# A change to a kernel

A Trainium2 kernel in Tile for eight cores. Each change is traced through the code before it is run; then its result is given, and at the end why.

## The inputs

From the reference program:

~~~python
kernel_name = 'mk_conv_seq_d1_conv_nchw512_r2_6f6ea7'
_drawn_inputs = setup_float32
def setup_float32(seed: int=0):
    np.random.seed(seed)
    _w = jnp.asarray
    def _rec_inputs():
        import jax
        import jax.numpy as jnp
        _gk = jax.random.key(0)
        x = 7.22e-05 + 1 * jax.random.normal(jax.random.fold_in(_gk, 1), (4, 256, 32, 32), jnp.float32)
        return x
    x = _rec_inputs()
    def _L0_conv_setup():
        import jax, jax.numpy as jnp
        import numpy as np
        N_HEADS = 4
        N_GROUPS = 32
        EPS = 1e-05
        def _group_norm(x, w, b):
            bsz, c, h, wd = x.shape
            xg = x.reshape(bsz, N_GROUPS, c // N_GROUPS, h, wd)
            mean = xg.mean(axis=(2, 3, 4), keepdims=True)
            var = xg.var(axis=(2, 3, 4), keepdims=True)
            xg = (xg - mean) * jax.lax.rsqrt(var + EPS)
            x = xg.reshape(bsz, c, h, wd)
            return x * w[None, :, None, None] + b[None, :, None, None]
        def _conv1x1(x, w, b):
            return jnp.einsum('bchw,oc->bohw', x, w) + b[None, :, None, None]
        key = jax.random.key(0)
        ks = jax.random.split(key, 6)
        c = 256
        x = jax.random.normal(ks[0], (4, c, 32, 32), dtype=jnp.float32)
        s = 1.0 / np.sqrt(c)
        wq = jax.random.normal(ks[1], (c, c), dtype=jnp.float32) * s
        wk = jax.random.normal(ks[2], (c, c), dtype=jnp.float32) * s
        wv = jax.random.normal(ks[3], (c, c), dtype=jnp.float32) * s
        wp = jax.random.normal(ks[4], (c, c), dtype=jnp.float32) * s
        zeros = jnp.zeros((c,), dtype=jnp.float32)
        return {'x': x, 'gn_w': jnp.ones((c,), dtype=jnp.float32), 'gn_b': zeros, 'wq': wq, 'bq': zeros, 'wk': wk, 'bk': zeros, 'wv': wv, 'bv': zeros, 'wp': wp, 'bp': zeros}
    _L0_conv_all = _L0_conv_setup()
    _L0_conv_in = {k: v for k, v in _L0_conv_all.items() if k in ('gn_w', 'gn_b', 'wq', 'bq', 'wk', 'bk', 'wv', 'bv', 'wp', 'bp')}
    del _L0_conv_all
    return {'x': x, 'L0_conv_gn_w': _L0_conv_in['gn_w'], 'L0_conv_gn_b': _L0_conv_in['gn_b'], 'L0_conv_wq': _L0_conv_in['wq'], 'L0_conv_bq': _L0_conv_in['bq'], 'L0_conv_wk': _L0_conv_in['wk'], 'L0_conv_bk': _L0_conv_in['bk'], 'L0_conv_wv': _L0_conv_in['wv'], 'L0_conv_bv': _L0_conv_in['bv'], 'L0_conv_wp': _L0_conv_in['wp'], 'L0_conv_bp': _L0_conv_in['bp']}
def setup_float32(seed=0):
    import zlib
    import numpy as np
    out = dict(_drawn_inputs(seed))
    spreads = {'L0_conv_gn_w': (1.0, 0.2),
     'L0_conv_gn_b': (0.0, 0.1),
     'L0_conv_bq': (0.0, 0.8),
     'L0_conv_bk': (0.0, 0.8),
     'L0_conv_bv': (0.0, 0.1),
     'L0_conv_bp': (0.0, 0.1)}
    factors = {}
    for name, (base, spread) in spreads.items():
        noise = np.random.default_rng([zlib.crc32(name.encode()), seed]).standard_normal(out[name].shape)
        drawn = base * np.exp(spread * noise) if base else spread * noise
        out[name] = jnp.asarray(drawn.astype(out[name].dtype))
    for name, factor in factors.items():
        out[name] = (out[name] * factor).astype(out[name].dtype)
    return out
def setup_inputs():
    return {k: jnp.asarray(v).astype(jnp.bfloat16) for k, v in setup_float32(0).items()}
~~~

## The kernel

This version passes the check below.

~~~python
import concourse.bass as bass
import concourse.mybir as mybir
from concourse.libnrt import PhysicalAddress, get_dma_mask_from_physical, logical_to_physical_core_id
from concourse.masks import make_identity
BF = mybir.dt.bfloat16
F32 = mybir.dt.float32
AF = mybir.ActivationFunctionType
ALU = mybir.AluOpType
ET = mybir.EngineType
C = 256
T = 1024
TQ = 512
NB = 4
QB = 128
EPS = 1e-5
def input_shard_spec():
    return {"x": (("core_a", "core_b"), None, None, None)}
def kernel(tc, ins, outs):
    nc = tc.nc
    x = ins["x"][:, :, :, :].rearrange("b (ct p) h w -> (b ct) p (h w)", p=128)
    out = outs[0]
    pid = nc.partition_id(engines=[ET.PE, ET.DVE, ET.Pool])
    half = pid % 2
    from contextlib import ExitStack
    with ExitStack() as st:
        cp = st.enter_context(tc.tile_pool(name="cp", bufs=1))
        pp = st.enter_context(tc.tile_pool(name="pp", bufs=4))
        sp = st.enter_context(tc.tile_pool(name="spsum", bufs=2, space=bass.MemoryType.PSUM))
        mp = st.enter_context(tc.tile_pool(name="mpsum", bufs=2, space=bass.MemoryType.PSUM))
        ap_ = st.enter_context(tc.tile_pool(name="apsum", bufs=2, space=bass.MemoryType.PSUM))
        xt = cp.tile([128, 2, T], BF, name="xt")
        for ct in range(2):
            nc.sync.dma_start(out=xt[:, ct, :], in_=x[ct])
        wn = {}
        for i, n in enumerate(("wq", "wk", "wv", "wp")):
            wn[n] = cp.tile([128, 2, C], BF, name=n + "_n")
            nc.scalar.dma_start(out=wn[n][:], in_=ins["L0_conv_" + n][:, :].rearrange("(ot p) c -> p ot c", p=128))
        vec_names = ["gn_w", "gn_b", "bq", "bk", "bv", "bp"]
        vrow = cp.tile([12, 128], BF, name="vrow")
        for i, n in enumerate(vec_names):
            nc.gpsimd.dma_start(out=vrow[2 * i : 2 * i + 2, :], in_=ins["L0_conv_" + n][:].rearrange("(ct p) -> ct p", p=128))
        ident = cp.tile([128, 128], BF, name="ident")
        make_identity(nc, ident[:])
        gmat = cp.tile([128, 128], F32, name="gmat")
        nc.gpsimd.memset(gmat[:], 0.125)
        g3 = gmat[:].rearrange("p (g e) -> p g e", e=8)
        nc.gpsimd.affine_select(out=g3, in_=g3, compare_op=ALU.is_ge, fill=0.0, base=0, pattern=[[-8, 16], [0, 8]], channel_multiplier=1)
        nc.gpsimd.affine_select(out=g3, in_=g3, compare_op=ALU.is_ge, fill=0.0, base=7, pattern=[[8, 16], [0, 8]], channel_multiplier=-1)
        v_sb = cp.tile([128, 8, 4, 65], BF, name="v_sb")
        nc.gpsimd.memset(v_sb[:, :, :, 64:65], 1.0)
        vps = mp.tile([128, 12], BF, tag="m", name="vps")
        nc.tensor.transpose(vps[:], vrow[:], ident[0:12, 0:12])
        vcol = cp.tile([128, 6, 2], F32, name="vcol")
        nc.vector.tensor_copy(vcol[:].rearrange("p a b -> p (a b)"), vps[:])
        gw, gb, bq, bk, bv, bp = (vcol[:, i, :] for i in range(6))
        bvb = cp.tile([128, 2], BF, name="bvb")
        nc.vector.tensor_copy(bvb[:], bv)
        wt = {}
        for n in ("wq", "wk", "wv", "wp"):
            ps = mp.tile([128, 2, C], BF, tag="m", name="wps")
            for ct in range(2):
                for ot in range(2):
                    nc.tensor.transpose(ps[:, ct, ot * 128 : ot * 128 + 128], wn[n][:, ot, ct * 128 : ct * 128 + 128], ident[:])
            wt[n] = cp.tile([128, 2, C], BF, name=n + "_t")
            nc.scalar.copy(wt[n][:], ps[:])
        st6 = cp.tile([128, 2, 2, 6], F32, name="st6")
        mv = cp.tile([128, 2, 2], F32, name="mv")
        s2 = cp.tile([128, 2, 2], F32, name="s2")
        for ct in range(2):
            for hh in range(2):
                nc.vector.bn_stats(out=st6[:, ct, hh, :], in_=xt[:, ct, hh * 512 : hh * 512 + 512])
            nc.vector.bn_aggr(out=mv[:, ct, :], in_=st6[:, ct].rearrange("p a b -> p (a b)"))
        nc.vector.tensor_copy(s2[:, :, 0], mv[:, :, 0])
        tmp = cp.tile([128, 2], F32, name="tmp")
        nc.vector.tensor_tensor(out=tmp[:], in0=mv[:, :, 0], in1=mv[:, :, 0], op=ALU.mult)
        nc.vector.tensor_tensor(out=s2[:, :, 1], in0=mv[:, :, 1], in1=tmp[:], op=ALU.add)
        gps = mp.tile([128, 2, 2], F32, tag="m", name="gps")
        nc.tensor.matmul(gps[:].rearrange("p a b -> p (a b)"), lhsT=gmat[:], rhs=s2[:].rearrange("p a b -> p (a b)"), start=True, stop=True)
        gs = cp.tile([128, 2, 2], F32, name="gs")
        nc.vector.tensor_copy(gs[:], gps[:])
        var = cp.tile([128, 2], F32, name="var")
        nc.vector.tensor_tensor(out=tmp[:], in0=gs[:, :, 0], in1=gs[:, :, 0], op=ALU.mult)
        nc.vector.tensor_tensor(out=var[:], in0=gs[:, :, 1], in1=tmp[:], op=ALU.subtract)
        epst = cp.tile([128, 1], F32, name="epst")
        nc.vector.memset(epst[:], EPS)
        rstd = cp.tile([128, 2], F32, name="rstd")
        nc.scalar.activation(rstd[:], var[:], AF.Ln, bias=epst[:])
        nc.scalar.activation(rstd[:], rstd[:], AF.Exp, scale=-0.5)
        A = cp.tile([128, 2], F32, name="A")
        B = cp.tile([128, 2], F32, name="B")
        nc.vector.tensor_tensor(out=A[:], in0=rstd[:], in1=gw, op=ALU.mult)
        nc.vector.tensor_tensor(out=tmp[:], in0=gs[:, :, 0], in1=A[:], op=ALU.mult)
        nc.vector.tensor_tensor(out=B[:], in0=gb, in1=tmp[:], op=ALU.subtract)
        xn = cp.tile([128, 2, T], BF, name="xn")
        for ct in range(2):
            nc.vector.tensor_scalar(out=xn[:, ct, :], in0=xt[:, ct, :], scalar1=A[:, ct : ct + 1], scalar2=B[:, ct : ct + 1], op0=ALU.mult, op1=ALU.add)
        bps = mp.tile([128, 2], F32, tag="m", name="bps")
        for ot in range(2):
            for ct in range(2):
                nc.tensor.matmul(bps[:, ot : ot + 1], lhsT=wt["wp"][:, ct, ot * 128 : ot * 128 + 128], rhs=bvb[:, ct : ct + 1], start=(ct == 0), stop=(ct == 1))
        bo = cp.tile([128, 2], F32, name="bo")
        nc.vector.tensor_tensor(out=bo[:], in0=bps[:], in1=bp, op=ALU.add)
        xb = cp.tile([128, 2, TQ], F32, name="xb")
        q_sb = [cp.tile([128, TQ], BF, name=f"q{p}") for p in range(2)]
        k_sb = [cp.tile([128, T], BF, name=f"k{p}") for p in range(2)]
        def proj_q(p):
            ps = mp.tile([128, TQ], F32, tag="m", name="qps")
            for ct in range(2):
                nc.tensor.matmul(ps[:], lhsT=wt["wq"][:, ct, p * 128 : p * 128 + 128], rhs=xn[:, ct, bass.ds(half * TQ, TQ)], start=(ct == 0), stop=(ct == 1))
            nc.vector.tensor_scalar(out=q_sb[p][:], in0=ps[:], scalar1=bq[:, p : p + 1], scalar2=None, op0=ALU.add)
        def proj_k(p, hh):
            ps = mp.tile([128, 512], F32, tag="m", name="kps")
            for ct in range(2):
                nc.tensor.matmul(ps[:], lhsT=wt["wk"][:, ct, p * 128 : p * 128 + 128], rhs=xn[:, ct, hh * 512 : hh * 512 + 512], start=(ct == 0), stop=(ct == 1))
            nc.vector.tensor_scalar(out=k_sb[p][:, hh * 512 : hh * 512 + 512], in0=ps[:], scalar1=bk[:, p : p + 1], scalar2=None, op0=ALU.add)
        def proj_v(tt):
            ps = mp.tile([128, 2, C], F32, tag="m", name="vps2")
            for u in range(2):
                t = 2 * tt + u
                for ct in range(2):
                    nc.tensor.matmul(ps[:, u, :], lhsT=xn[:, ct, t * 128 : t * 128 + 128], rhs=wt["wv"][:, ct, :], start=(ct == 0), stop=(ct == 1))
            nc.vector.tensor_copy(v_sb[:, 2 * tt : 2 * tt + 2, :, 0:64], ps[:].rearrange("p u (h d) -> p u h d", d=64))
        proj_q(0)
        proj_k(0, 0)
        proj_k(0, 1)
        proj_q(1)
        proj_k(1, 0)
        proj_k(1, 1)
        for tt in range(4):
            proj_v(tt)
        for ct in range(2):
            nc.vector.tensor_scalar(out=xb[:, ct, :], in0=xt[:, ct, bass.ds(half * TQ, TQ)], scalar1=bo[:, ct : ct + 1], scalar2=None, op0=ALU.add)
        res = [cp.tile([128, 2, QB], BF, name=f"res{b}") for b in range(NB)]
        recv = [cp.tile([128, 8, 2, QB], BF, name=f"recv{b}") for b in range(NB)]
        for b in range(NB):
            av = ap_.tile([128, 4, 65], F32, name="av")
            for p in range(2):
                for g in range(2):
                    s = sp.tile([128, 2, 4, QB], F32, name="s")
                    for t4 in range(4):
                        t = 4 * g + t4
                        for j in range(2):
                            nc.tensor.matmul(s[:, j, t4, :], lhsT=k_sb[p][64 * j : 64 * j + 64, t * 128 : t * 128 + 128], rhs=q_sb[p][64 * j : 64 * j + 64, b * QB : b * QB + QB], start=True, stop=True)
                    e = pp.tile([128, 2, 4, QB], BF, name="e")
                    nc.scalar.activation(e[:], s[:], AF.Exp, scale=0.125)
                    for j in range(2):
                        h = 2 * p + j
                        for t4 in range(4):
                            t = 4 * g + t4
                            first = p == 0 and g == 0 and j == 0 and t4 == 0
                            last = p == 1 and g == 1 and j == 1 and t4 == 3
                            nc.tensor.matmul(av[:, h, :], lhsT=e[:, j, t4, :], rhs=v_sb[:, t, h, :], start=first, stop=last, skip_group_check=True)
            r = pp.tile([128, 4], F32, name="r")
            nc.vector.reciprocal(r[:], av[:, :, 64])
            a = pp.tile([128, 4, 64], BF, name="a")
            nc.vector.tensor_tensor(out=a[:], in0=av[:, :, 0:64], in1=r[:].unsqueeze(2).to_broadcast([128, 4, 64]), op=ALU.mult)
            tps = mp.tile([128, 2, QB], BF, tag="m", name="tps")
            for ct in range(2):
                nc.tensor.transpose(tps[:, ct, :], a[:, 2 * ct : 2 * ct + 2, :].rearrange("p h d -> p (h d)"), ident[:])
            at = pp.tile([128, 2, QB], BF, name="at")
            nc.vector.tensor_copy(at[:], tps[:])
            ops = mp.tile([128, 2, QB], F32, tag="m", name="ops")
            for ot in range(2):
                for ct in range(2):
                    nc.tensor.matmul(ops[:, ot, :], lhsT=wt["wp"][:, ct, ot * 128 : ot * 128 + 128], rhs=at[:, ct, :], start=(ct == 0), stop=(ct == 1))
            nc.vector.tensor_tensor(out=res[b][:], in0=ops[:], in1=xb[:, :, b * QB : b * QB + QB], op=ALU.add)
        out_v = out[:, :, :, :].rearrange("b (ct p) h w -> p (b ct) (h w)", p=128)
        with tc.collective(replica_groups=[list(range(8))], shared_outs=[r_[:] for r_ in recv], sems=NB) as cc:
            for arm in tc.SwitchCoreId([ET.Pool, ET.SP], n=128):
                rank = arm.logical % 8
                if rank:
                    dst = PhysicalAddress.from_phys(logical_to_physical_core_id(arm.logical - rank))
                    mask = get_dma_mask_from_physical(int(arm) % 128, logical_to_physical_core_id(arm.logical - rank))
                    slot = (rank % 2) * 4 + rank // 2
                    for b in range(NB):
                        cc.remote_dma(recv[b][:, slot], res[b][:], remote_sem=cc.sems[b], pid=dst.pnc, routing_id=dst.rid, dma_engine_mask=mask)
                else:
                    cc.wait_entry_barrier(synchronizes=[recv[0][:]])
                    total = 0
                    for r_ in range(1, 8):
                        m = get_dma_mask_from_physical(logical_to_physical_core_id(arm.logical + r_), int(arm) % 128)
                        total += bin(m).count("1")
                    for b in range(NB):
                        nc.sync.dma_start(out=out_v[:, 0:2, b * QB : b * QB + QB], in_=res[b][:])
                        cc.wait_inc(cc.sems[b], total, acquire=[recv[b][:]])
                        nc.sync.dma_start(out=out_v[:, 2:8, b * QB : b * QB + QB], in_=recv[b][:, 1:4].rearrange("p r c q -> p (r c) q"))
                        nc.sync.dma_start(out=out_v[:, :, TQ + b * QB : TQ + b * QB + QB], in_=recv[b][:, 4:8].rearrange("p r c q -> p (r c) q"))
~~~

## The check

Each version is built for the chip and then run in the instruction-level simulator with its race detector on. The run must end, and the outputs must be finite and agree with the reference within bounds. A version can fail by a data race, a semaphore race, a deadlock, NaN or inf, wrong values, a read of memory that it has not written, or a refusal by the build. The simulator fills memory that was never written with NaN and refuses most reads of bytes that still belong to an earlier tile. Tile gives a tile its slot at its first write; tiles of one tag take their slots in the order in which the code first writes them, while other ready work may be reordered; a deadlock over slots is found when the kernel is built. The race detector takes semaphore waits and drains, with what follows from them, as order. Queue order serves between TensorE's matmuls and transposes, except in the row-tile case below; on another engine it does not order a compute instruction's write after an earlier compute instruction's read, whatever the distance. It also counts as data races, when nothing orders them, two engines on one PSUM bank and 32-partition quadrant, reads included; two matmuls from different row tiles of one tiling mode into one bank and quadrant; and two Pool instructions in which different Q7 cores both read or both write the same 16 partitions, the cores being counted from each operand's start partition. A wait on an engine's compute instruction covers its earlier compute instructions. Most reads of SBUF or PSUM bytes last written under another tensor's name are refused, padding included.

## Change 1, to the kernel above

~~~diff
--- before.py
+++ after.py
@@ -9,179 +9,277 @@
 ET = mybir.EngineType
 C = 256
 T = 1024
-TQ = 512
 NB = 4
-QB = 128
 EPS = 1e-5
+WARM = 9
 def input_shard_spec():
-    return {"x": (("core_a", "core_b"), None, None, None)}
+    return {
+        "x": (("core_a", "core_b"), None, None, None),
+        "L0_conv_wq": ("hbm", None),
+        "L0_conv_wk": ("hbm", None),
+        "L0_conv_wv": ("hbm", None),
+        "L0_conv_bq": ("hbm",),
+        "L0_conv_bk": ("hbm",),
+        "L0_conv_bv": ("hbm",),
+    }
 def kernel(tc, ins, outs):
     nc = tc.nc
     x = ins["x"][:, :, :, :].rearrange("b (ct p) h w -> (b ct) p (h w)", p=128)
-    out = outs[0]
-    pid = nc.partition_id(engines=[ET.PE, ET.DVE, ET.Pool])
-    half = pid % 2
+    out_v = outs[0][:, :, :, :].rearrange("b (ct p) h w -> p (b ct) (h w)", p=128)
+    pid = nc.partition_id(engines=[ET.PE, ET.Pool])
+    mine = pid % 2
+    theirs = 1 - mine
     from contextlib import ExitStack
     with ExitStack() as st:
         cp = st.enter_context(tc.tile_pool(name="cp", bufs=1))
         pp = st.enter_context(tc.tile_pool(name="pp", bufs=4))
-        sp = st.enter_context(tc.tile_pool(name="spsum", bufs=2, space=bass.MemoryType.PSUM))
-        mp = st.enter_context(tc.tile_pool(name="mpsum", bufs=2, space=bass.MemoryType.PSUM))
-        ap_ = st.enter_context(tc.tile_pool(name="apsum", bufs=2, space=bass.MemoryType.PSUM))
+        sp = st.enter_context(tc.tile_pool(name="spsum", bufs=3, space=bass.MemoryType.PSUM))
+        ap_ = st.enter_context(tc.tile_pool(name="apsum", bufs=1, space=bass.MemoryType.PSUM))
+        mp = st.enter_context(tc.tile_pool(name="mpsum", bufs=1, space=bass.MemoryType.PSUM))
+        recv = [cp.tile([128, 8, 256], BF, name=f"recv{i}") for i in range(NB)]
+        arecv = cp.tile([128, NB, 128], BF, name="arecv")
+        cc = st.enter_context(
+            tc.collective(replica_groups=[list(range(8))], shared_outs=[arecv[:]] + [r[:] for r in recv], sems=1 + NB)
+        )
+        st.enter_context(tc.manual_schedule(engines={ET.PE, ET.Activation, ET.DVE}))
         xt = cp.tile([128, 2, T], BF, name="xt")
-        for ct in range(2):
-            nc.sync.dma_start(out=xt[:, ct, :], in_=x[ct])
-        wn = {}
-        for i, n in enumerate(("wq", "wk", "wv", "wp")):
-            wn[n] = cp.tile([128, 2, C], BF, name=n + "_n")
-            nc.scalar.dma_start(out=wn[n][:], in_=ins["L0_conv_" + n][:, :].rearrange("(ot p) c -> p ot c", p=128))
-        vec_names = ["gn_w", "gn_b", "bq", "bk", "bv", "bp"]
-        vrow = cp.tile([12, 128], BF, name="vrow")
-        for i, n in enumerate(vec_names):
-            nc.gpsimd.dma_start(out=vrow[2 * i : 2 * i + 2, :], in_=ins["L0_conv_" + n][:].rearrange("(ct p) -> ct p", p=128))
+        vrow = cp.tile([9, 128], BF, name="vrow")
+        wn = {n: cp.tile([128, C], BF, name=n + "_n") for n in ("wq", "wk", "wv")}
+        wpn = cp.tile([128, 2, C], BF, name="wp_n")
+        def ld_x(eng, ct, hh):
+            eng.dma_start(out=xt[:, ct, hh * 512 : hh * 512 + 512], in_=x[ct][:, hh * 512 : hh * 512 + 512])
+        def ld_w(eng, n):
+            eng.dma_start(out=wn[n][:], in_=ins["L0_conv_" + n][:, :])
+        def ld_v(eng, n, r, k):
+            eng.dma_start(out=vrow[r : r + k, :], in_=ins["L0_conv_" + n][:].rearrange("(k p) -> k p", p=128))
+        ld_x(nc.sync, 0, 0)
+        ld_x(nc.scalar, 0, 1)
+        ld_x(nc.sync, 1, 0)
+        ld_x(nc.scalar, 1, 1)
+        ld_w(nc.sync, "wk")
+        ld_w(nc.scalar, "wq")
+        ld_v(nc.sync, "gn_w", 0, 2)
+        ld_v(nc.sync, "bq", 6, 1)
+        ld_v(nc.sync, "bk", 7, 1)
+        ld_w(nc.sync, "wv")
+        nc.sync.dma_start(out=wpn[:], in_=ins["L0_conv_wp"][:, :].rearrange("(ot p) c -> p ot c", p=128))
+        ld_v(nc.gpsimd, "gn_b", 2, 2)
+        ld_v(nc.gpsimd, "bp", 4, 2)
+        ld_v(nc.gpsimd, "bv", 8, 1)
+        nc.scalar.preload_act_table(AF.Exp)
+        warm = cp.tile([128, 512], BF, name="warm")
+        nc.vector.memset(warm[:], 0.0)
         ident = cp.tile([128, 128], BF, name="ident")
         make_identity(nc, ident[:])
         gmat = cp.tile([128, 128], F32, name="gmat")
+        gmath = cp.tile([128, 128], F32, name="gmath")
         nc.gpsimd.memset(gmat[:], 0.125)
         g3 = gmat[:].rearrange("p (g e) -> p g e", e=8)
         nc.gpsimd.affine_select(out=g3, in_=g3, compare_op=ALU.is_ge, fill=0.0, base=0, pattern=[[-8, 16], [0, 8]], channel_multiplier=1)
         nc.gpsimd.affine_select(out=g3, in_=g3, compare_op=ALU.is_ge, fill=0.0, base=7, pattern=[[8, 16], [0, 8]], channel_multiplier=-1)
-        v_sb = cp.tile([128, 8, 4, 65], BF, name="v_sb")
+        nc.gpsimd.tensor_scalar(out=gmath[:], in0=gmat[:], scalar1=0.5, scalar2=None, op0=ALU.mult)
+        nhalf = cp.tile([128, 2], F32, name="nhalf")
+        nc.gpsimd.memset(nhalf[:], -0.5)
+        v_sb = cp.tile([128, 8, 2, 65], BF, name="v_sb")
         nc.gpsimd.memset(v_sb[:, :, :, 64:65], 1.0)
-        vps = mp.tile([128, 12], BF, tag="m", name="vps")
-        nc.tensor.transpose(vps[:], vrow[:], ident[0:12, 0:12])
-        vcol = cp.tile([128, 6, 2], F32, name="vcol")
-        nc.vector.tensor_copy(vcol[:].rearrange("p a b -> p (a b)"), vps[:])
-        gw, gb, bq, bk, bv, bp = (vcol[:, i, :] for i in range(6))
-        bvb = cp.tile([128, 2], BF, name="bvb")
-        nc.vector.tensor_copy(bvb[:], bv)
-        wt = {}
-        for n in ("wq", "wk", "wv", "wp"):
-            ps = mp.tile([128, 2, C], BF, tag="m", name="wps")
-            for ct in range(2):
+        wps = mp.tile([128, 512], F32, name="m")
+        for i in range(WARM):
+            nc.tensor.matmul(wps[:], lhsT=warm[:, 0:128], rhs=warm[:], start=True, stop=True)
+        st6 = cp.tile([128, 3, 6], F32, name="st6")
+        mv = cp.tile([128, 2, 2], F32, name="mv")
+        s2 = cp.tile([128, 3, 2], F32, name="s2")
+        junk = cp.tile([128, 2, 512], BF, name="junk")
+        nc.vector.bn_stats(out=st6[:, 0, :], in_=xt[:, 0, 0:512])
+        nc.scalar.activation(junk[:, 0, :], xt[:, 0, 512:1024], AF.Copy, scale=1.0 / 512, accum_out=s2[:, 1, 0:1])
+        nc.scalar.activation(junk[:, 1, :], xt[:, 0, 512:1024], AF.Square, scale=512.0**-0.5, accum_out=s2[:, 1, 1:2])
+        nc.vector.bn_stats(out=st6[:, 1, :], in_=xt[:, 1, 0:512])
+        nc.vector.bn_stats(out=st6[:, 2, :], in_=xt[:, 1, 512:1024])
+        nc.vector.bn_aggr(out=mv[:, 1, :], in_=st6[:, 1:3, :].rearrange("p a b -> p (a b)"))
+        nc.vector.bn_aggr(out=mv[:, 0, :], in_=st6[:, 0, :])
+        for j, (src, eps) in enumerate(((0, 2 * EPS), (1, EPS))):
+            k = 2 * j
+            nc.vector.tensor_scalar(out=s2[:, k, 1:2], in0=mv[:, src, 0:1], scalar1=mv[:, src, 0:1], scalar2=eps, op0=ALU.mult, op1=ALU.add)
+            nc.vector.tensor_tensor(out=s2[:, k, 1:2], in0=s2[:, k, 1:2], in1=mv[:, src, 1:2], op=ALU.add)
+            nc.vector.tensor_copy(s2[:, k, 0:1], mv[:, src, 0:1])
+        wT = sp.tile([128, 2, 8, 128], BF, name="s")
+        vps = mp.tile([128, 9], BF, name="m")
+        for w, n in enumerate(("wk", "wq", "wv")):
+            for ct in range(2):
+                nc.tensor.transpose(wT[:, 0, 2 * w + ct, :], wn[n][:, ct * 128 : ct * 128 + 128], ident[:])
+        nc.tensor.transpose(vps[:], vrow[:], ident[0:9, 0:9])
+        wt = cp.tile([128, 6, 128], BF, name="wt")
+        nc.scalar.copy(wt[:, 0:4, :], wT[:, 0, 0:4, :])
+        vcol = cp.tile([128, 9], F32, name="vcol")
+        gbb = cp.tile([128, 2], BF, name="gbb")
+        gps = ap_.tile([128, 2, 2], F32, name="av")
+        nc.tensor.matmul(gps[:, 0, :], lhsT=gmath[:], rhs=s2[:, 1, :], start=True, stop=False, skip_group_check=True)
+        nc.tensor.matmul(gps[:, 0, :], lhsT=gmath[:], rhs=s2[:, 0, :], start=False, stop=False, skip_group_check=True)
+        nc.tensor.matmul(gps[:, 1, :], lhsT=gmat[:], rhs=s2[:, 2, :], start=False, stop=True, skip_group_check=True)
+        nvar = cp.tile([128, 2], F32, name="nvar")
+        rstd = cp.tile([128, 2], F32, name="rstd")
+        A = cp.tile([128, 2], F32, name="A")
+        mu = cp.tile([128, 2], F32, name="mu")
+        for ct in range(2):
+            nc.vector.tensor_scalar(out=nvar[:, ct : ct + 1], in0=gps[:, ct, 0:1], scalar1=gps[:, ct, 0:1], scalar2=gps[:, ct, 1:2], op0=ALU.mult, op1=ALU.subtract)
+        nc.gpsimd.tensor_scalar(out=rstd[:], in0=nvar[:], scalar1=-1.0, scalar2=None, op0=ALU.mult)
+        nc.gpsimd.tensor_tensor(out=rstd[:], in0=rstd[:], in1=nhalf[:], op=ALU.pow)
+        nc.vector.tensor_copy(mu[:], gps[:, :, 0])
+        nc.vector.tensor_copy(vcol[:], vps[:])
+        nc.vector.tensor_copy(gbb[:], vps[:, 2:4])
+        nc.vector.tensor_tensor(out=A[:], in0=rstd[:], in1=vcol[:, 0:2], op=ALU.mult)
+        xn = cp.tile([128, 2, T], BF, name="xn")
+        for hh in range(2):
+            for ct in range(2):
+                sl = slice(hh * 512, hh * 512 + 512)
+                nc.vector.tensor_scalar(out=xn[:, ct, sl], in0=xt[:, ct, sl], scalar1=mu[:, ct : ct + 1], scalar2=A[:, ct : ct + 1], op0=ALU.subtract, op1=ALU.mult)
+        for k, off in enumerate((mine, theirs)):
+            for ot in range(2):
+                nc.tensor.transpose(wT[:, 1, 2 * k + ot, :], wpn[:, ot, bass.ds(off * 128, 128)], ident[:])
+        wpt = cp.tile([128, 2, 2, 128], BF, name="wpt")
+        nc.scalar.copy(wt[:, 4:6, :], wT[:, 0, 4:6, :])
+        nc.scalar.copy(wpt[:].rearrange("p a b c -> p (a b) c"), wT[:, 1, 0:4, :])
+        bps = mp.tile([128, 3], F32, name="m")
+        for k, w in enumerate((1, 0, 2)):
+            for ct in range(2):
+                nc.tensor.matmul(bps[:, k : k + 1], lhsT=wt[:, 2 * w + ct, :], rhs=gbb[:, ct : ct + 1], start=(k == 0 and ct == 0), stop=(k == 2 and ct == 1), skip_group_check=True)
+        bias = cp.tile([128, 3], F32, name="bias")
+        nc.vector.tensor_tensor(out=bias[:], in0=bps[:], in1=vcol[:, 6:9], op=ALU.add)
+        xres = cp.tile([128, 2, NB, 128], F32, name="xres")
+        for ct in range(2):
+            xv = xt[:, ct, :].rearrange("p (i r) -> p i r", r=256)
+            nc.gpsimd.tensor_scalar(out=xres[:, ct], in0=xv[:, :, bass.ds(mine * 128, 128)], scalar1=vcol[:, 4 + ct : 5 + ct], scalar2=None, op0=ALU.add)
+        k_sb = cp.tile([128, T], BF, name="k_sb")
+        q_sb = cp.tile([128, 8, 128], BF, name="q_sb")
+        def mm_k(ps, hh):
+            for ct in range(2):
+                nc.tensor.matmul(ps, lhsT=wt[:, ct, :], rhs=xn[:, ct, hh * 512 : hh * 512 + 512], start=(ct == 0), stop=(ct == 1))
+        def mm_q(ps, i0, n, which):
+            for ct in range(2):
+                xv = xn[:, ct, :].rearrange("p (i r) -> p i r", r=256)
+                nc.tensor.matmul(ps, lhsT=wt[:, 2 + ct, :], rhs=xv[:, i0 : i0 + n, bass.ds(which * 128, 128)], start=(ct == 0), stop=(ct == 1))
+        def ev_q(ps, b0, n):
+            nc.vector.tensor_scalar(out=q_sb[:, b0 : b0 + n, :], in0=ps, scalar1=bias[:, 0:1], scalar2=None, op0=ALU.add)
+        def mm_v(ps, t0):
+            for t in range(4):
+                for ct in range(2):
+                    nc.tensor.matmul(ps[:, t, :], lhsT=xn[:, ct, (t0 + t) * 128 : (t0 + t) * 128 + 128], rhs=wt[:, 4 + ct, :], start=(ct == 0), stop=(ct == 1))
+        def ev_v(ps, t0):
+            nc.vector.tensor_copy(v_sb[:, t0 : t0 + 4, :, 0:64], ps[:].rearrange("p t (h d) -> p t h d", d=64))
+        s_t = {}
+        e_t = {}
+        av_t = {}
+        def mm_s(n):
+            b, g = n // 2, n % 2
+            s = s_t[n] = sp.tile([128, 2, 4, 128], F32, name="s")
+            for t4 in range(4):
+                t = 4 * g + t4
+                for j in range(2):
+                    nc.tensor.matmul(s[:, j, t4, :], lhsT=k_sb[64 * j : 64 * j + 64, t * 128 : t * 128 + 128], rhs=q_sb[64 * j : 64 * j + 64, b, :], start=True, stop=True)
+        def do_exp(n):
+            e = e_t[n] = pp.tile([128, 2, 4, 128], BF, name="e")
+            if n == 15:
+                for u in range(2):
+                    nc.scalar.activation(e[:, :, 2 * u : 2 * u + 2], s_t[n][:, :, 2 * u : 2 * u + 2], AF.Exp, scale=0.125)
+            else:
+                nc.scalar.activation(e[:], s_t[n][:], AF.Exp, scale=0.125)
+        def mm_av(n):
+            b, g = n // 2, n % 2
+            if g == 0:
+                av_t[b] = ap_.tile([128, 2, 65], F32, name="av")
+            for t4 in range(4):
+                for j in range(2):
+                    nc.tensor.matmul(
+                        av_t[b][:, j, :],
+                        lhsT=e_t[n][:, j, t4, :],
+                        rhs=v_sb[:, 4 * g + t4, j, :],
+                        start=(g == 0 and t4 == 0 and j == 0),
+                        stop=(g == 1 and t4 == 3 and j == 1),
+                        skip_group_check=True,
+                    )
+        a_t = {}
+        atp = cp.tile([128, NB, 128], BF, name="atp")
+        ato = cp.tile([128, NB, 128], BF, name="ato")
+        def norm(b):
+            r = pp.tile([128, 2], F32, name="r")
+            nc.vector.reciprocal(r[:], av_t[b][:, :, 64])
+            a_t[b] = pp.tile([128, 2, 64], BF, name="a")
+            nc.vector.tensor_tensor(out=a_t[b][:], in0=av_t[b][:, :, 0:64], in1=r[:].unsqueeze(2).to_broadcast([128, 2, 64]), op=ALU.mult)
+        def transp(b):
+            tps = mp.tile([128, 128], BF, name="m")
+            nc.tensor.transpose(tps[:], a_t[b][:].rearrange("p h d -> p (h d)"), ident[:])
+            dst = atp if b < NB else ato
+            nc.vector.tensor_scalar(out=dst[:, b % NB, :], in0=tps[:], scalar1=bias[:, 2:3], scalar2=None, op0=ALU.add)
+        def proj(i):
+            ops = mp.tile([128, 2, 128], F32, name="m")
+            for k, src in enumerate((arecv, ato)):
                 for ot in range(2):
-                    nc.tensor.transpose(ps[:, ct, ot * 128 : ot * 128 + 128], wn[n][:, ot, ct * 128 : ct * 128 + 128], ident[:])
-            wt[n] = cp.tile([128, 2, C], BF, name=n + "_t")
-            nc.scalar.copy(wt[n][:], ps[:])
-        st6 = cp.tile([128, 2, 2, 6], F32, name="st6")
-        mv = cp.tile([128, 2, 2], F32, name="mv")
-        s2 = cp.tile([128, 2, 2], F32, name="s2")
-        for ct in range(2):
-            for hh in range(2):
-                nc.vector.bn_stats(out=st6[:, ct, hh, :], in_=xt[:, ct, hh * 512 : hh * 512 + 512])
-            nc.vector.bn_aggr(out=mv[:, ct, :], in_=st6[:, ct].rearrange("p a b -> p (a b)"))
-        nc.vector.tensor_copy(s2[:, :, 0], mv[:, :, 0])
-        tmp = cp.tile([128, 2], F32, name="tmp")
-        nc.vector.tensor_tensor(out=tmp[:], in0=mv[:, :, 0], in1=mv[:, :, 0], op=ALU.mult)
-        nc.vector.tensor_tensor(out=s2[:, :, 1], in0=mv[:, :, 1], in1=tmp[:], op=ALU.add)
-        gps = mp.tile([128, 2, 2], F32, tag="m", name="gps")
-        nc.tensor.matmul(gps[:].rearrange("p a b -> p (a b)"), lhsT=gmat[:], rhs=s2[:].rearrange("p a b -> p (a b)"), start=True, stop=True)
-        gs = cp.tile([128, 2, 2], F32, name="gs")
-        nc.vector.tensor_copy(gs[:], gps[:])
-        var = cp.tile([128, 2], F32, name="var")
-        nc.vector.tensor_tensor(out=tmp[:], in0=gs[:, :, 0], in1=gs[:, :, 0], op=ALU.mult)
-        nc.vector.tensor_tensor(out=var[:], in0=gs[:, :, 1], in1=tmp[:], op=ALU.subtract)
-        epst = cp.tile([128, 1], F32, name="epst")
-        nc.vector.memset(epst[:], EPS)
-        rstd = cp.tile([128, 2], F32, name="rstd")
-        nc.scalar.activation(rstd[:], var[:], AF.Ln, bias=epst[:])
-        nc.scalar.activation(rstd[:], rstd[:], AF.Exp, scale=-0.5)
-        A = cp.tile([128, 2], F32, name="A")
-        B = cp.tile([128, 2], F32, name="B")
-        nc.vector.tensor_tensor(out=A[:], in0=rstd[:], in1=gw, op=ALU.mult)
-        nc.vector.tensor_tensor(out=tmp[:], in0=gs[:, :, 0], in1=A[:], op=ALU.mult)
-        nc.vector.tensor_tensor(out=B[:], in0=gb, in1=tmp[:], op=ALU.subtract)
-        xn = cp.tile([128, 2, T], BF, name="xn")
-        for ct in range(2):
-            nc.vector.tensor_scalar(out=xn[:, ct, :], in0=xt[:, ct, :], scalar1=A[:, ct : ct + 1], scalar2=B[:, ct : ct + 1], op0=ALU.mult, op1=ALU.add)
-        bps = mp.tile([128, 2], F32, tag="m", name="bps")
-        for ot in range(2):
-            for ct in range(2):
-                nc.tensor.matmul(bps[:, ot : ot + 1], lhsT=wt["wp"][:, ct, ot * 128 : ot * 128 + 128], rhs=bvb[:, ct : ct + 1], start=(ct == 0), stop=(ct == 1))
-        bo = cp.tile([128, 2], F32, name="bo")
-        nc.vector.tensor_tensor(out=bo[:], in0=bps[:], in1=bp, op=ALU.add)
-        xb = cp.tile([128, 2, TQ], F32, name="xb")
-        q_sb = [cp.tile([128, TQ], BF, name=f"q{p}") for p in range(2)]
-        k_sb = [cp.tile([128, T], BF, name=f"k{p}") for p in range(2)]
-        def proj_q(p):
-            ps = mp.tile([128, TQ], F32, tag="m", name="qps")
-            for ct in range(2):
-                nc.tensor.matmul(ps[:], lhsT=wt["wq"][:, ct, p * 128 : p * 128 + 128], rhs=xn[:, ct, bass.ds(half * TQ, TQ)], start=(ct == 0), stop=(ct == 1))
-            nc.vector.tensor_scalar(out=q_sb[p][:], in0=ps[:], scalar1=bq[:, p : p + 1], scalar2=None, op0=ALU.add)
-        def proj_k(p, hh):
-            ps = mp.tile([128, 512], F32, tag="m", name="kps")
-            for ct in range(2):
-                nc.tensor.matmul(ps[:], lhsT=wt["wk"][:, ct, p * 128 : p * 128 + 128], rhs=xn[:, ct, hh * 512 : hh * 512 + 512], start=(ct == 0), stop=(ct == 1))
-            nc.vector.tensor_scalar(out=k_sb[p][:, hh * 512 : hh * 512 + 512], in0=ps[:], scalar1=bk[:, p : p + 1], scalar2=None, op0=ALU.add)
-        def proj_v(tt):
-            ps = mp.tile([128, 2, C], F32, tag="m", name="vps2")
-            for u in range(2):
-                t = 2 * tt + u
-                for ct in range(2):
-                    nc.tensor.matmul(ps[:, u, :], lhsT=xn[:, ct, t * 128 : t * 128 + 128], rhs=wt["wv"][:, ct, :], start=(ct == 0), stop=(ct == 1))
-            nc.vector.tensor_copy(v_sb[:, 2 * tt : 2 * tt + 2, :, 0:64], ps[:].rearrange("p u (h d) -> p u h d", d=64))
-        proj_q(0)
-        proj_k(0, 0)
-        proj_k(0, 1)
-        proj_q(1)
-        proj_k(1, 0)
-        proj_k(1, 1)
-        for tt in range(4):
-            proj_v(tt)
-        for ct in range(2):
-            nc.vector.tensor_scalar(out=xb[:, ct, :], in0=xt[:, ct, bass.ds(half * TQ, TQ)], scalar1=bo[:, ct : ct + 1], scalar2=None, op0=ALU.add)
-        res = [cp.tile([128, 2, QB], BF, name=f"res{b}") for b in range(NB)]
-        recv = [cp.tile([128, 8, 2, QB], BF, name=f"recv{b}") for b in range(NB)]
-        for b in range(NB):
-            av = ap_.tile([128, 4, 65], F32, name="av")
-            for p in range(2):
-                for g in range(2):
-                    s = sp.tile([128, 2, 4, QB], F32, name="s")
-                    for t4 in range(4):
-                        t = 4 * g + t4
-                        for j in range(2):
-                            nc.tensor.matmul(s[:, j, t4, :], lhsT=k_sb[p][64 * j : 64 * j + 64, t * 128 : t * 128 + 128], rhs=q_sb[p][64 * j : 64 * j + 64, b * QB : b * QB + QB], start=True, stop=True)
-                    e = pp.tile([128, 2, 4, QB], BF, name="e")
-                    nc.scalar.activation(e[:], s[:], AF.Exp, scale=0.125)
-                    for j in range(2):
-                        h = 2 * p + j
-                        for t4 in range(4):
-                            t = 4 * g + t4
-                            first = p == 0 and g == 0 and j == 0 and t4 == 0
-                            last = p == 1 and g == 1 and j == 1 and t4 == 3
-                            nc.tensor.matmul(av[:, h, :], lhsT=e[:, j, t4, :], rhs=v_sb[:, t, h, :], start=first, stop=last, skip_group_check=True)
-            r = pp.tile([128, 4], F32, name="r")
-            nc.vector.reciprocal(r[:], av[:, :, 64])
-            a = pp.tile([128, 4, 64], BF, name="a")
-            nc.vector.tensor_tensor(out=a[:], in0=av[:, :, 0:64], in1=r[:].unsqueeze(2).to_broadcast([128, 4, 64]), op=ALU.mult)
-            tps = mp.tile([128, 2, QB], BF, tag="m", name="tps")
-            for ct in range(2):
-                nc.tensor.transpose(tps[:, ct, :], a[:, 2 * ct : 2 * ct + 2, :].rearrange("p h d -> p (h d)"), ident[:])
-            at = pp.tile([128, 2, QB], BF, name="at")
-            nc.vector.tensor_copy(at[:], tps[:])
-            ops = mp.tile([128, 2, QB], F32, tag="m", name="ops")
-            for ot in range(2):
-                for ct in range(2):
-                    nc.tensor.matmul(ops[:, ot, :], lhsT=wt["wp"][:, ct, ot * 128 : ot * 128 + 128], rhs=at[:, ct, :], start=(ct == 0), stop=(ct == 1))
-            nc.vector.tensor_tensor(out=res[b][:], in0=ops[:], in1=xb[:, :, b * QB : b * QB + QB], op=ALU.add)
-        out_v = out[:, :, :, :].rearrange("b (ct p) h w -> p (b ct) (h w)", p=128)
-        with tc.collective(replica_groups=[list(range(8))], shared_outs=[r_[:] for r_ in recv], sems=NB) as cc:
-            for arm in tc.SwitchCoreId([ET.Pool, ET.SP], n=128):
-                rank = arm.logical % 8
-                if rank:
-                    dst = PhysicalAddress.from_phys(logical_to_physical_core_id(arm.logical - rank))
-                    mask = get_dma_mask_from_physical(int(arm) % 128, logical_to_physical_core_id(arm.logical - rank))
-                    slot = (rank % 2) * 4 + rank // 2
-                    for b in range(NB):
-                        cc.remote_dma(recv[b][:, slot], res[b][:], remote_sem=cc.sems[b], pid=dst.pnc, routing_id=dst.rid, dma_engine_mask=mask)
-                else:
-                    cc.wait_entry_barrier(synchronizes=[recv[0][:]])
-                    total = 0
-                    for r_ in range(1, 8):
-                        m = get_dma_mask_from_physical(logical_to_physical_core_id(arm.logical + r_), int(arm) % 128)
-                        total += bin(m).count("1")
-                    for b in range(NB):
-                        nc.sync.dma_start(out=out_v[:, 0:2, b * QB : b * QB + QB], in_=res[b][:])
-                        cc.wait_inc(cc.sems[b], total, acquire=[recv[b][:]])
-                        nc.sync.dma_start(out=out_v[:, 2:8, b * QB : b * QB + QB], in_=recv[b][:, 1:4].rearrange("p r c q -> p (r c) q"))
-                        nc.sync.dma_start(out=out_v[:, :, TQ + b * QB : TQ + b * QB + QB], in_=recv[b][:, 4:8].rearrange("p r c q -> p (r c) q"))
+                    nc.tensor.matmul(ops[:, ot, :], lhsT=wpt[:, 1 - k, ot, :], rhs=src[:, i, :], start=(k == 0 and ot == 0), stop=(k == 1 and ot == 1), skip_group_check=True)
+            nc.vector.tensor_tensor(out=recv[i][:, 0:2, 0:128], in0=ops[:], in1=xres[:, :, i, :], op=ALU.add)
+        pb = sp.tile([128, 2, 512], F32, name="s")
+        pc = sp.tile([128, 2, 512], F32, name="s")
+        mm_k(pb[:, 0, :], 0)
+        nc.scalar.activation(k_sb[:, 0:512], pb[:, 0, :], AF.Identity, bias=bias[:, 1:2])
+        mm_q(pb[:, 1, 0:256], 0, 2, theirs)
+        ev_q(pb[:, 1, 0:256], 0, 2)
+        mm_k(pc[:, 0, :], 1)
+        nc.vector.tensor_scalar(out=k_sb[:, 512:1024], in0=pc[:, 0, :], scalar1=bias[:, 1:2], scalar2=None, op0=ALU.add)
+        mm_s(0)
+        do_exp(0)
+        mm_q(pc[:, 1, 0:256], 2, 2, theirs)
+        va = mp.tile([128, 4, 128], F32, name="m")
+        mm_v(va, 0)
+        ev_q(pc[:, 1, 0:256], 2, 2)
+        mm_s(1)
+        do_exp(1)
+        ev_v(va, 0)
+        mm_s(2)
+        vb = mp.tile([128, 4, 128], F32, name="m")
+        mm_v(vb, 4)
+        ev_v(vb, 4)
+        qo = mp.tile([128, 512], F32, name="m")
+        mm_q(qo[:], 0, 4, mine)
+        ev_q(qo[:], 4, 4)
+        for b in range(2 * NB):
+            if b == NB:
+                for arm in tc.SwitchCoreId([ET.Pool, ET.SP], n=128):
+                    rank = arm.logical % 8
+                    phys = logical_to_physical_core_id(arm.logical - rank + (rank ^ 1))
+                    dst = PhysicalAddress.from_phys(phys)
+                    mask = get_dma_mask_from_physical(int(arm) % 128, phys)
+                    back = get_dma_mask_from_physical(phys, int(arm) % 128)
+                    cc.remote_dma(arecv[:], atp[:], remote_sem=cc.sems[NB], pid=dst.pnc, routing_id=dst.rid, dma_engine_mask=mask)
+                    cc.wait_inc(cc.sems[NB], bin(back).count("1"), acquire=[arecv[:]])
+            for n in (2 * b + 3, 2 * b + 4):
+                if n < 16:
+                    mm_s(n)
+            for n in (2 * b + 2, 2 * b + 3):
+                if n < 16:
+                    do_exp(n)
+            if b:
+                transp(b - 1)
+            mm_av(2 * b)
+            mm_av(2 * b + 1)
+            norm(b)
+            if b >= NB + 2:
+                proj(b - 2 - NB)
+        transp(2 * NB - 1)
+        proj(NB - 2)
+        proj(NB - 1)
+        for arm in tc.SwitchCoreId([ET.Pool, ET.SP], n=128):
+            rank = arm.logical % 8
+            bt, h = rank // 2, rank % 2
+            if rank:
+                phys = logical_to_physical_core_id(arm.logical - rank)
+                dst = PhysicalAddress.from_phys(phys)
+                mask = get_dma_mask_from_physical(int(arm) % 128, phys)
+                for i in range(NB):
+                    for ct in range(2):
+                        cc.remote_dma(recv[i][:, 2 * bt + ct, h * 128 : h * 128 + 128], recv[i][:, ct, 0:128], remote_sem=cc.sems[i], pid=dst.pnc, routing_id=dst.rid, dma_engine_mask=mask)
+            else:
+                total = 0
+                for r_ in range(1, 8):
+                    m = get_dma_mask_from_physical(logical_to_physical_core_id(arm.logical + r_), int(arm) % 128)
+                    total += 2 * bin(m).count("1")
+                for i in range(NB):
+                    cc.wait_inc(cc.sems[i], total, acquire=[recv[i][:]])
+                    nc.sync.dma_start(out=out_v[:, :, i * 256 : i * 256 + 256], in_=recv[i][:])
~~~

### Trace

1. The diff, in order.
 - `TQ` and `QB` go and `WARM = 9` comes. The spec shards wq, wk, wv and their biases over "hbm", so each core holds 128 of their output rows.
 - `pid` is read on PE and Pool only; `mine`/`theirs` replace `half`.
 - PSUM pools: `spsum` bufs 3, `apsum` 1, `mpsum` 1. `recv` becomes 4 tiles [128, 8, 256], and `arecv` [128, 4, 128] is new.
 - The collective opens early with `sems=1 + NB`; `manual_schedule` covers PE, Activation and DVE.
 - Loads are split over queues; `vrow` is [9, 128].
 - Statistics: part on ScalarE with `accum_out`, power on Pool, gn_b folded into `bias`.
 - `wT` and `wpt` hold the transposed weights; `xres` is made on Pool.
 - Attention runs 8 query blocks of 128 over two local heads, through `mm_s`, `do_exp`, `mm_av`, `norm` and `transp`.
 - Blocks 0..3 go to `atp`, 4..7 to `ato`; a pairwise exchange sends `atp` into the partner's `arecv` on `sems[NB]`.
 - `proj` writes `recv[i][:, 0:2, 0:128]`; ranks 1..7 send to rank 0, which stores. `wait_entry_barrier` is removed.

2. PSUM space. `s` is 2·4·128·4 = 4096 B, two banks, times 3 = 6 banks. `av` and `m` take one each: 8 of 8 banks. `wT` in bf16 is 2·8·128·2 = 4096 B, equal to `s`. The sum fits exactly.

3. Can the `s` slots deadlock under the fixed order? The writers are wT, pb, pc, s0, s1, s2, and so on. s0 takes wT's slot after the ScalarE copy into `wpt`, which precedes `do_exp(0)`. s1 takes pb's after the k copy and `ev_q`, both earlier. s2 takes pc's after the second `ev_q`, which precedes `mm_s(2)`. In trip b, s(2b+3) and s(2b+4) need exps 2b and 2b+1, issued earlier: b=0 needs exps 0 and 1, b=3 needs 6 and 7, and the last writer s15 at b=6 needs exp 12, issued at b=5. No cycle appears.

4. `e` has 4 slots. Trip b writes e(2b+2) and e(2b+3), which need `mm_av(2b-2)` and `mm_av(2b-1)` from trip b-1. `av` has one slot, and `norm(b-1)` precedes `mm_av(2b)`. For `m`, the sequence wps, vps, bps, va, vb, qo, tps, ops has each reader before the next first write. These slots close.

5. Statistics. For ct 0, `gmath` is 0.0625, applied to s2[:,1] (ScalarE half) and s2[:,0] (bn half plus `2 * EPS`), giving the mean and E[x²]+EPS. For ct 1, `gmat` is applied to s2[:,2] with EPS. The first matmul's `start=True` clears the bank's bits, the second adds, and the third lands on clear bits and overwrites, as the Trainium skill's PSUM page describes. `nvar` = mean² − E = −(var+eps), and Pool negates it before the power −0.5, so the base is positive. One PSUM tensor input plus PSUM pointer scalars is allowed by that page, since pointer scalars do not count. Pool touches only SBUF here.

6. Biases: columns 0, 1, 2 of `bps` use weights 1, 0, 2, which are wq, wk, wv, and vcol[:, 6:9] is bq, bk, bv. The v bias is added after the softmax, whose weights sum to one. This matches. `wpt[:, 1 - k]` pairs `arecv` with the partner's columns and `ato` with the own ones, also right.

7. `ev_q` writes [128, 2, 128] from a [128, 256] source, and `mm_q` pairs a flat output with a 3-D moving operand. The element counts agree (256, later 512). Whether the builder wants equal ranks is not printed, so no finding rests on it.

8. The exchange: is `atp` whole when it is read? The line is `cc.remote_dma(arecv[:], atp[:], ...)`, under `if b == NB:` at the head of trip 4. `atp` is written only by `transp(b)` through `dst[:, b % NB, :]` with b < 4. The call is `if b: transp(b - 1)`, below the exchange in the same trip.
 - Trip 0: no transp.
 - Trip 1: transp(0) writes atp[:, 0].
 - Trip 2: transp(1) writes atp[:, 1].
 - Trip 3: transp(2) writes atp[:, 2].
 - Trip 4: first the remote DMA of `atp[:]`, all 4·128 columns, then transp(3), which writes atp[:, 3].
 So 128 of 512 columns (256 B per partition) have no earlier writer.

9. Could anything else fill atp[:, 3] or hold the DMA back? No memset touches `atp`, whose tile has one slot and no other writer. Dependencies follow traced accesses: the DMA depends on the three earlier writes, while transp(3)'s write comes after it as a write after a read. Tile therefore orders the late write behind the DMA instead of ahead of it. The fault exists on every core and every schedule.

10. Where it goes: the unwritten block is NaN-filled and would land in the partner's arecv[:, 3, :]. `proj(3)` multiplies it by `wpt`, so recv[3], and the last 256 tokens of every image, would become NaN if the read itself were let through. The unwritten read comes first.

11. Remaining places. The removed `wait_entry_barrier` stood in rank 0's arm, where no remote DMA was issued; now every rank issues one in the exchange. How `remote_dma` waits for its peer is not printed. Final counts: each of seven senders sends two DMAs per i, and `total += 2 * bin(m).count("1")` matches. Rank r lands at rows 2·bt+ct, columns h·128, disjoint from rank 0's [0:2, 0:128].

12. Weighing: slots, banks, counts and arithmetic close. Step 8 is certain: the exchange sends block 3 of `atp` before it is produced. The forecast is a read of never-written memory, with NaN in the output as its consequence if the read is only noticed downstream.

Verdict before the run: it reads memory that it has not written, or goes out of bounds (chance of passing: 4 in 100).

### Result

The version read memory that it had not written, or went out of bounds.

~~~text
concourse.bass_interp.WorkerFailure: Worker process crashed during simulation: 3 (exit code 1)
Worker 3 raised RuntimeError: Attempt to read data for sbuf tensor atp_243 (id: 40) accessed memory that's partially uninitialized
~~~

## Trying a fix

Step 8 found this fault: worker 3's refused, partially uninitialized tensor `atp_243` is `atp`, whose last 128 of 512 columns the exchange reads too early. A repair that keeps the one send of `atp[:]` has to place the exchange after `transp(3)` and before `proj(0)`; moving it directly below the transposition keeps the other engines' order.

~~~diff
--- before.py
+++ after.py
@@ -241,4 +241,12 @@
         ev_q(qo[:], 4, 4)
         for b in range(2 * NB):
+            for n in (2 * b + 3, 2 * b + 4):
+                if n < 16:
+                    mm_s(n)
+            for n in (2 * b + 2, 2 * b + 3):
+                if n < 16:
+                    do_exp(n)
+            if b:
+                transp(b - 1)
             if b == NB:
                 for arm in tc.SwitchCoreId([ET.Pool, ET.SP], n=128):
@@ -250,12 +258,4 @@
                     cc.remote_dma(arecv[:], atp[:], remote_sem=cc.sems[NB], pid=dst.pnc, routing_id=dst.rid, dma_engine_mask=mask)
                     cc.wait_inc(cc.sems[NB], bin(back).count("1"), acquire=[arecv[:]])
-            for n in (2 * b + 3, 2 * b + 4):
-                if n < 16:
-                    mm_s(n)
-            for n in (2 * b + 2, 2 * b + 3):
-                if n < 16:
-                    do_exp(n)
-            if b:
-                transp(b - 1)
             mm_av(2 * b)
             mm_av(2 * b + 1)
~~~

All four blocks of `atp` now have a writer before the send, so the DMA waits for `transp(3)`. The first reader of `arecv`, `proj(0)` in trip 6, still follows the announced count. Slots, totals and the order on PE, ScalarE and VectorE stay as they were. The remaining risk is a fault that the refused read hid, such as readiness of the peers without `wait_entry_barrier`; passing is likelier. Chance of passing: 79 in 100.

The patched version passed the check.

The run confirms that the patched version passes the check, with the exchange below `transp(3)`; it was not run on a chip. The patch cures the fault: the send now reads four written blocks. A send of all of `atp[:]` can never rightly precede the last block. This move is not the only possible repair, though: by the code, each block could instead be sent on its own after its `transp`, with the announced total raised to match. The head of trip 5 would also serve by the code, because `proj(0)` comes in trip 6. The two hunks make one move and were tested together.

## Why change 1 failed

Tile tracks hazards from the order in which the code is traced, so a read is held only behind the writes traced before it, and a producer traced later is held behind the read. Before the change there was no exchange of this kind: the sends of `res[b]` stood after the whole block loop, when each was written.

A chip would be harmed too: by the code, the partner receives stale SBUF bytes and the stored output takes them in.

The trace in hindsight. The forecast was right. Step 8 decided it, and its trip list and 128 of 512 columns recount correctly; step 9 rightly found no other writer. Step 10's path into `recv[3]` holds by the code but was not run, as the read was refused first. Step 7 left operand ranks open and step 11 left the removed `wait_entry_barrier` open, because the peer wait of `remote_dma` is not printed; the patched version keeps both places, so the check accepts them.

To carry over. When a send of a whole buffer is placed inside a software-pipelined loop, list which trip writes each block and confirm that the last write is traced before the send, since Tile orders a later write behind the read.
